# A change to a kernel

A Trainium2 kernel in Tile for eight cores. Each change is traced through the code before it is run; then its result is given, and at the end why.

## The inputs

From the reference program:

~~~python
kernel_name = 'mk_early_fusion_d1_tok_img1024_r4_a06761'
~~~

The reference program's inputs, by name, type and shape, before any split over the cores:

~~~text
x: bfloat16 [16, 3, 96, 96]
txt: bfloat16 [16, 77, 256]
L0_tok_ln1_g: bfloat16 [768]
L0_tok_ln1_b: bfloat16 [768]
L0_tok_W_proj: bfloat16 [768, 256]
L0_tok_b_proj: bfloat16 [256]
L0_tok_ln2_g: bfloat16 [256]
L0_tok_ln2_b: bfloat16 [256]
L0_tok_cls_token: bfloat16 [1, 1, 256]
L0_tok_pos_emb: bfloat16 [1, 37, 256]
L0_attn_w_attn: bfloat16 [768, 256]
L0_attn_w_proj: bfloat16 [256, 256]
L0_ffn_gate_w: bfloat16 [256, 8]
L0_ffn_w1: bfloat16 [8, 256, 1024]
L0_ffn_b1: bfloat16 [8, 1024]
L0_ffn_w2: bfloat16 [8, 1024, 256]
L0_ffn_b2: bfloat16 [8, 256]
~~~

## The kernel

This version passes the check below.

~~~python
import numpy as np
import ml_dtypes
import concourse.bass as bass
from concourse import mybir
from concourse.replica_groups import get_cc_xor_peer_info
BF = mybir.dt.bfloat16
F32 = mybir.dt.float32
F16 = mybir.dt.float16
U32 = mybir.dt.uint32
I32 = mybir.dt.int32
AF = mybir.ActivationFunctionType
ALU = mybir.AluOpType
AX = mybir.AxisListType
RANKS = ("core_a", "core_b", "hbm")
T = 114
CAP = 64
ZR = 101
NEG = -1.0e30
GROUP = [list(range(8))]
def input_shard_spec():
    return {
        "x": (RANKS, None, None, None),
        "txt": (RANKS, None, None),
    }
def _consts():
    n = np.arange(128)
    ident = np.eye(128, dtype=np.float32)
    mask = np.where(n[None, :] > n[:, None], NEG, 0.0).astype(np.float32)
    tri = (n[:, None] < n[None, :]).astype(np.float32)
    hm = (n[:, None] // 16 == np.arange(8)[None, :]).astype(np.float32)
    base = np.tile(float(CAP) * np.arange(8, dtype=np.float32), (128, 1))
    return np.concatenate([-ident, mask, tri, hm, base], 1)
def _slots():
    q, e, p = np.meshgrid(np.arange(4), np.arange(8), np.arange(16), indexing="ij")
    return (e * CAP + q * 16 + p).reshape(-1).astype(np.float16)[None].repeat(128, 0)
def kernel(tc, ins, outs):
    nc = tc.nc
    E = mybir.EngineType
    with tc.manual_schedule(engines={E.PE, E.DVE, E.Activation, E.SP}):
        _kernel(tc, nc, ins, outs)
def _kernel(tc, nc, ins, outs):
    V, S, P, PE = nc.vector, nc.scalar, nc.gpsimd, nc.tensor
    E = mybir.EngineType
    out = outs[0]
    g = {k[3:] if k.startswith("L0_") else k: v for k, v in ins.items()}
    cmat = _consts()
    cdram = nc.inline_tensor(cmat.astype(ml_dtypes.bfloat16), "cmat")
    e8_dram = nc.inline_tensor(np.arange(8, dtype=np.uint32)[None].repeat(128, 0), "e8c")
    io_dram = nc.inline_tensor(_slots(), "slotc")
    with tc.sbuf_pool(name="sb", bufs=1) as sb, tc.psum_pool(name="ps", bufs=7) as ps, tc.psum_pool(name="pd", bufs=1) as pd:
        def bank(shape, dt=F32):
            return ps.tile(shape, dt, name="bank", tag="bank")
        def row(ap):
            return ap.rearrange("(a d) -> a d", a=1)
        zero = sb.tile([128, 512], BF, name="zero")
        V.memset(zero[:], 0.0)
        ones = sb.tile([128, 128], BF, name="ones")
        V.memset(ones[:], 1.0)
        dummy = pd.tile([128, 512], F32, name="dummy")
        def warm(n, dep=None):
            for _ in range(n):
                rhs = zero[:] if dep is None else dep
                PE.matmul(dummy[0:128, 0 : rhs.free_size()], lhsT=zero[0 : rhs.partition_size(), 0:128], rhs=rhs, start=True, stop=True)
        x36 = sb.tile([36, 16, 6, 16], BF, name="x36")
        xw = sb.tile([36, 6, 16, 16], BF, name="xw")
        wt = sb.tile([128, 2, 3, 256], BF, name="wt")
        gb = sb.tile([128, 2, 2, 3], BF, name="gb")
        ident = sb.tile([128, 128], BF, name="ident")
        P.memset(ident[:], 1.0)
        P.affine_select(out=ident[:], in_=ident[:], pattern=[[1, 128]], compare_op=ALU.is_equal, fill=0.0, base=0, channel_multiplier=-1)
        epsT = sb.tile([128, 1], F32, name="epsT")
        P.memset(epsT[:], 1e-5)
        xc = sb.tile([128, 2, 3, 2, 64], BF, name="xc")
        xsq = sb.tile([128, 2, 3, 2, 64], BF, name="xsq")
        P.memset(xc[:], 0.0)
        P.memset(xsq[:], 0.0)
        wg = sb.tile([128, 2, 3, 256], F16, name="wg")
        hb = sb.tile([T, 2, 256], BF, name="hb")
        pb = sb.tile([T, 256], BF, name="pb")
        P.memset(pb[:], 0.0)
        cst = sb.tile([128, cmat.shape[1]], BF, name="cst")
        bpr = sb.tile([1, 256], BF, name="bpr")
        g2 = sb.tile([ZR, 256], BF, name="g2")
        wa = sb.tile([128, 6, 256], BF, name="wa")
        wp = sb.tile([128, 2, 256], BF, name="wp")
        gw = sb.tile([128, 2, 8], BF, name="gw")
        iota = sb.tile([T, 512], F16, name="iota")
        e8 = sb.tile([T, 8], U32, name="e8")
        b1n = sb.tile([8, 128], BF, name="b1n")
        b2r = sb.tile([1, 256], BF, name="b2r")
        w1 = sb.tile([128, 2, 1024], BF, name="w1")
        w2 = sb.tile([128, 8, 256], BF, name="w2")
        e01 = sb.tile([1, 2], BF, name="e01")
        P.memset(e01[:, 0:1], 0.0)
        P.memset(e01[:, 1:2], 1.0)
        S.preload_act_table_set("natural_log_exp_and_others")
        nc.sync.dma_start(out=x36[:].rearrange("p i w j -> p (i w j)"), in_=g["x"].rearrange("b c (h i) v -> (b c h) (i v)", i=16))
        nc.scalar.dma_start(out=gb[:, 0], in_=g["tok_ln1_g"].rearrange("(a p c) -> p a c", a=2, c=3))
        nc.sync.dma_start(out=wt[:].rearrange("p a c e -> p a (c e)"), in_=g["tok_W_proj"].rearrange("(a p c) e -> p a (c e)", a=2, c=3))
        nc.sync.dma_start(out=gb[:, 1], in_=g["tok_ln1_b"].rearrange("(a p c) -> p a c", a=2, c=3))
        nc.sync.dma_start(out=bpr[:], in_=row(g["tok_b_proj"]))
        nc.sync.dma_start(out=wa[:], in_=g["attn_w_attn"].rearrange("(j p) c -> p j c", p=128))
        nc.sync.dma_start(out=hb[37:T], in_=g["txt"].rearrange("b t d -> t b d"))
        nc.sync.dma_start(out=hb[0:1], in_=g["tok_cls_token"][0].unsqueeze(1).to_broadcast([1, 2, 256]))
        nc.sync.dma_start(out=hb[1:37], in_=g["tok_ln2_b"].rearrange("(a b d) -> a b d", a=1, b=1).to_broadcast([36, 2, 256]))
        nc.sync.dma_start(out=pb[0:37], in_=g["tok_pos_emb"][0])
        nc.sync.dma_start(out=g2[:], in_=row(g["tok_ln2_g"]).to_broadcast([ZR, 256]))
        nc.sync.dma_start(out=cst[:], in_=cdram[:, :])
        nc.sync.dma_start(out=wp[:], in_=g["attn_w_proj"].rearrange("(j p) c -> p j c", p=128))
        nc.sync.dma_start(out=gw[:], in_=g["ffn_gate_w"].rearrange("(k p) e -> p k e", p=128))
        nc.sync.dma_start(out=iota[:], in_=io_dram[0:T, :])
        nc.sync.dma_start(out=e8[:], in_=e8_dram[0:T, :])
        ex = bass.ds(nc.sync.partition_id(), 1)
        nc.sync.dma_start(out=b1n[:], in_=g["ffn_b1"][ex].rearrange("a (j p) -> (a j) p", p=128))
        nc.sync.dma_start(out=b2r[:], in_=g["ffn_b2"][ex])
        nc.sync.dma_start(out=w1[:], in_=g["ffn_w1"][ex].rearrange("a (k p) f -> p (a k) f", p=128))
        nc.sync.dma_start(out=w2[:], in_=g["ffn_w2"][ex].rearrange("a (k p) f -> p (a k) f", p=128))
        nident = cst[:, 0:128]
        mask = cst[:, 128:256]
        tri = cst[:, 256:384]
        hm = cst[:, 384:392]
        base = cst[:, 392:400]
        warm(7)
        xv = x36[:].rearrange("p i w j -> p w i j")
        V.tensor_copy(xw[:, 0:3], xv[:, 0:3])
        S.copy(xw[:, 3:5], xv[:, 3:5])
        P.tensor_copy(xw[:, 5:6], xv[:, 5:6])
        gf = sb.tile([128, 6], F32, name="gf")
        V.tensor_copy(gf[:], gb[:, 0].rearrange("p a c -> p (a c)"))
        xt_ps = [bank([128, 3, 2, 6, 6]) for _ in range(2)]
        for ih in range(2):
            for w in range(6):
                PE.matmul(
                    xt_ps[ih][:, :, :, :, w].rearrange("p c b h -> p b c h"),
                    lhsT=xw[:, w, ih * 8 : ih * 8 + 8, :].rearrange("p i j -> p (i j)"),
                    rhs=ident[0:36, 0:36].rearrange("p (b c h) -> p b c h", b=2, c=3),
                    start=True,
                    stop=True,
                )
        warm(2)
        def scale_w(eng, j):
            ih, c = j // 3, j % 3
            if eng is S:
                S.mul(wg[:, ih, c, :], wt[:, ih, c, :], gf[:, j : j + 1])
            else:
                V.tensor_scalar(wg[:, ih, c, :], wt[:, ih, c, :], gf[:, j : j + 1], None, op0=ALU.mult)
        def xin(t, ih):
            return t[:, ih].rearrange("p c b n -> p (c b) n")[:, :, 1:37], xt_ps[ih][:].rearrange("p c b h w -> p (c b) (h w)")
        scale_w(V, 0)
        V.tensor_copy(*xin(xc, 0))
        S.activation(*xin(xsq, 1), AF.Square)
        V.tensor_copy(*xin(xc, 1))
        S.activation(*xin(xsq, 0), AF.Square)
        for j in (1, 2, 3):
            scale_w(V, j)
        for j in (4, 5):
            scale_w(S, j)
        def tok(t, j):
            return t[:, j // 3, j % 3].rearrange("p b n -> p (b n)")[:, 0:ZR]
        su_ps = bank([ZR, 2])
        for j in range(6):
            PE.matmul(su_ps[:, 0:1], lhsT=tok(xc, j), rhs=ones[:, 0:1], start=(j == 0), stop=(j == 5))
        for j in range(6):
            PE.matmul(su_ps[:, 1:2], lhsT=tok(xsq, j), rhs=ones[:, 0:1], start=(j == 0), stop=(j == 5))
        z_ps = bank([ZR, 256])
        for j in range(6):
            PE.matmul(z_ps[:], lhsT=tok(xc, j), rhs=wg[:, j // 3, j % 3, :], start=(j == 0), stop=False)
        waT = sb.tile([128, 2, 768], BF, name="waT")
        def wa_t(half, c):
            t_ps = bank([128, 3, 128], BF)
            for jj in range(3):
                PE.transpose(t_ps[:, jj, :], wa[:, half * 3 + jj, c * 128 : c * 128 + 128], ident[:])
            return lambda: S.copy(waT[:, c, half * 384 : half * 384 + 384], t_ps[:].rearrange("p a b -> p (a b)"))
        gv_ps = bank([2, 256])
        for j in range(6):
            PE.matmul(gv_ps[:], lhsT=gb[:, :, j // 3, j % 3], rhs=wt[:, j // 3, j % 3, :], start=(j == 0), stop=False)
        PE.matmul(gv_ps[:], lhsT=e01[:], rhs=bpr[:], start=False, stop=True)
        wa_e = []
        st = sb.tile([ZR, 8], F32, name="st")
        sr = sb.tile([ZR, 2], F16, name="sr")
        var, vr0, l1, is2, nh1, s2 = (st[:, i : i + 1] for i in range(6))
        V.tensor_copy(st[:, 6:8], su_ps[:])
        V.tensor_tensor(s2, st[:, 6:7], st[:, 6:7], op=ALU.mult)
        V.tensor_scalar(sr[:, 0:1], st[:, 6:7], -1.0 / 768, None, op0=ALU.mult)
        V.scalar_tensor_tensor(vr0, s2, -1.0 / 768, st[:, 7:8], op0=ALU.mult, op1=ALU.add)
        V.tensor_scalar(var, vr0, 0.0, None, op0=ALU.max)
        S.activation(l1, var, AF.Ln, bias=epsT[0:ZR], scale=1.0 / 768)
        S.activation(sr[:, 1:2], l1, AF.Exp, scale=0.5)
        S.activation(is2, l1, AF.Exp, scale=-1.0)
        V.tensor_scalar(nh1, l1, -0.5, None, op0=ALU.mult)
        gv = sb.tile([2, 256], F16, name="gv")
        S.copy(gv[:], gv_ps[:])
        id16 = sb.tile([128, 128], F16, name="id16")
        P.tensor_copy(id16[:], ident[:])
        r_ps = bank([2, ZR], F16)
        PE.transpose(r_ps[:], sr[:], id16[0:ZR, 0:ZR])
        srT = sb.tile([2, ZR], F16, name="srT")
        V.tensor_copy(srT[:], r_ps[:])
        wa_e.append(wa_t(0, 0))
        wa_e.append(wa_t(0, 1))
        PE.matmul(z_ps[:], lhsT=srT[:], rhs=gv[:], start=False, stop=True)
        wa_e[0]()
        wa_e.append(wa_t(1, 0))
        wa_e.append(wa_t(1, 1))
        h = sb.tile([T, 2, 256], F32, name="h")
        P.tensor_tensor(h[:], hb[:], pb[:].unsqueeze(1).to_broadcast([T, 2, 256]), op=ALU.add)
        P.memset(g2[0:1], 0.0)
        P.memset(g2[64:65], 0.0)
        bs = sb.tile([ZR, 6], F32, name="bs")
        mv = sb.tile([ZR, 4], F32, name="mv")
        V.bn_stats(bs[:], z_ps[:])
        V.bn_aggr(mv[:, 0:2], bs[:])
        S.activation(mv[:, 2:3], mv[:, 1:2], AF.Ln, bias=epsT[0:ZR], scale=is2)
        S.activation(mv[:, 3:4], mv[:, 2:3], AF.Exp, scale=-0.5, bias=nh1)
        wa_e[1]()
        wa_e[2]()
        zg = sb.tile([ZR, 256], F32, name="zg")
        V.scalar_tensor_tensor(zg[:], z_ps[:], mv[:, 0:1], g2[:], op0=ALU.subtract, op1=ALU.mult)
        wpT = sb.tile([128, 2, 264], F16, name="wpT")
        wp_ps = bank([128, 2, 2, 128], BF)
        for c in range(2):
            for jj in range(2):
                PE.transpose(wp_ps[:, c, jj, :], wp[:, jj, c * 128 : c * 128 + 128], ident[:])
        cm_ps = bank([128, 8])
        for k in range(2):
            PE.matmul(cm_ps[:], lhsT=ones[:], rhs=gw[:, k, :], start=(k == 0), stop=(k == 1))
        gwc = sb.tile([128, 2, 8], F32, name="gwc")
        gwb = sb.tile([128, 2, 8], F16, name="gwb")
        for k in range(2):
            V.scalar_tensor_tensor(gwc[:, k, :], cm_ps[:], -1.0 / 256, gw[:, k, :], op0=ALU.mult, op1=ALU.add)
        xn = sb.tile([T, 2, 256], F16, name="xn")
        xnT = sb.tile([128, 2, 2, T], F16, name="xnT")
        lst = [(sb.tile([T, 6], F32, name=f"lb{b}"), sb.tile([T, 4], F32, name=f"lm{b}")) for b in range(2)]
        def add_h(b):
            V.scalar_tensor_tensor(h[0:37, b, :], zg[64 * b : 64 * b + 37, :], mv[64 * b : 64 * b + 37, 3:4], h[0:37, b, :], op0=ALU.mult, op1=ALU.add)
        def stats(b):
            V.bn_stats(lst[b][0][:], h[:, b, :])
        def aggr(b):
            V.bn_aggr(lst[b][1][:, 0:2], lst[b][0][:])
        def rstd(mm, n):
            S.activation(mm[:, 2:3], mm[:, 1:2], AF.Ln, bias=epsT[0:n], scale=1.0)
            S.activation(mm[:, 3:4], mm[:, 2:3], AF.Exp, scale=-0.5)
        hmx = sb.tile([128, 8, T], F16, name="hmx")
        P.tensor_copy(hmx[:], hm.unsqueeze(2).to_broadcast([128, 8, T]))
        id32 = sb.tile([128, 128], F32, name="id32")
        P.tensor_copy(id32[:], ident[:])
        own = [sb.tile([T, 256], BF, name=f"own{b}") for b in range(2)]
        allf = [sb.tile([T, 7, 256], BF, name=f"allf{b}") for b in range(2)]
        for b in range(2):
            P.memset(allf[b][:], 0.0)
        qT = sb.tile([128, 2, 2, T], F16, name="qT")
        kT = sb.tile([128, 2, 2, T], F16, name="kT")
        kx = sb.tile([128, 2, 2, 8, T], F16, name="kx")
        va = sb.tile([T, 2, 16, 17], F16, name="va")
        P.memset(va[:, :, :, 16:17], 1.0)
        hl = sb.tile([T, 2, 8], F32, name="hl")
        hT = sb.tile([128, 2, 2, T], F32, name="hT")
        def normed(b):
            V.tensor_scalar(xn[:, b, :], h[:, b, :], lst[b][1][:, 0:1], lst[b][1][:, 3:4], op0=ALU.subtract, op1=ALU.mult)
            t_ps = bank([128, 2, 128], F16)
            for c in range(2):
                PE.transpose(t_ps[:, c, 0:T], xn[:, b, c * 128 : c * 128 + 128], id16[0:T, 0:T])
            if b == 0:
                return lambda: V.tensor_copy(xnT[:, :, b, :], t_ps[:, :, 0:T])
            return lambda: S.copy(xnT[:, :, b, :], t_ps[:, :, 0:T])
        def h_t(b):
            t_ps = bank([128, 2, 128])
            for c in range(2):
                PE.transpose(t_ps[:, c, 0:T], h[:, b, c * 128 : c * 128 + 128], id32[0:T, 0:T])
            return lambda: S.copy(hT[:, b], t_ps[:, :, 0:T])
        def h_logits(b):
            l_ps = bank([T, 8])
            for c in range(2):
                PE.matmul(l_ps[:], lhsT=hT[:, b, c, :], rhs=gwc[:, c, :], start=(c == 0), stop=(c == 1))
            V.tensor_copy(hl[:, b, :], l_ps[:])
        def keys(b):
            k_ps = bank([128, 2, T])
            for hc in range(2):
                for c in range(2):
                    PE.matmul(k_ps[:, hc, :], lhsT=waT[:, c, 256 + hc * 128 : 384 + hc * 128], rhs=xnT[:, c, b], start=(c == 0), stop=(c == 1))
            S.copy(kT[:, b], k_ps[:])
        def queries(b):
            q_ps = bank([128, 2, T])
            for hc in range(2):
                for c in range(2):
                    PE.matmul(q_ps[:, hc, :], lhsT=waT[:, c, hc * 128 : hc * 128 + 128], rhs=xnT[:, c, b], start=(c == 0), stop=(c == 1))
            S.mul(qT[:, b], q_ps[:], 0.25)
        def values(b):
            v_ps = bank([T, 256])
            for c in range(2):
                PE.matmul(v_ps[:], lhsT=xnT[:, c, b, :], rhs=waT[:, c, 512:768], start=(c == 0), stop=(c == 1))
            S.copy(va[:, b, :, 0:16], v_ps[:].rearrange("p (h d) -> p h d", h=16))
        def mk_kx(b, hc, eng=V):
            eng.tensor_tensor(kx[:, b, hc], kT[:, b, hc].unsqueeze(1).to_broadcast([128, 8, T]), hmx[:], op=ALU.mult)
        warm(4)
        add_h(0)
        stats(0)
        aggr(0)
        add_h(1)
        rstd(lst[0][1], T)
        hT_e = h_t(0)
        warm(2)
        stats(1)
        wa_e[3]()
        xn_e = normed(0)
        aggr(1)
        rstd(lst[1][1], T)
        V.tensor_copy(gwb[:], gwc[:])
        hT_e()
        xn_e()
        warm(1)
        keys(0)
        xn_e = normed(1)
        xn_e()
        queries(0)
        hT_e = h_t(1)
        mk_kx(0, 0)
        keys(1)
        queries(1)
        mk_kx(0, 1)
        hT_e()
        mx = sb.tile([T, 2, 4, 4], BF, name="mx")
        pT = sb.tile([T, 2, 16, T], F16, name="pT")
        pM = sb.tile([T, 2, 16, T], F16, name="pM")
        on = sb.tile([T, 2, 256], F16, name="on")
        rec = sb.tile([T, 2, 16], F32, name="rec")
        oT = sb.tile([128, 2, 2, T], F16, name="oT")
        h2 = sb.tile([T, 2, 256], F32, name="h2")
        lg = sb.tile([T, 2, 8], F32, name="lg")
        o_ps = [None, None]
        jk = sb.tile([T, 4, T], BF, name="jk")
        def pass1(u):
            b, qd = u // 4, u % 4
            hc, e0 = qd // 2, (qd % 2) * 4
            s_ps = bank([T, 4, T])
            if u < 3:
                PE.matmul(s_ps[:], lhsT=ident[0:T, 0:T], rhs=mask[0:T, 0:T].unsqueeze(1).to_broadcast([T, 4, T]), start=True, stop=False)
            PE.matmul(s_ps[:], lhsT=qT[:, b, hc, :], rhs=kx[:, b, hc, e0 : e0 + 4, :], start=(u >= 3), stop=True)
            if u < 3:
                V.tensor_reduce(mx[:, b, qd, :], s_ps[:], axis=AX.X, op=ALU.max)
            else:
                for e in range(4):
                    V.tensor_tensor_reduce(jk[:, e, :], s_ps[:, e, :], mask[0:T, 0:T], scale=1.0, scalar=NEG, op0=ALU.add, op1=ALU.max, accum_out=mx[:, b, qd, e : e + 1])
        def pass2(u, parts=1, between=None):
            b, qd = u // 4, u % 4
            hc, e0, n = qd // 2, (qd % 2) * 4, 4 // parts
            for p in range(parts):
                st_ps = bank([T, n, T])
                for e in range(p * n, p * n + n):
                    PE.matmul(st_ps[:, e - p * n, :], lhsT=kx[:, b, hc, e0 + e, :], rhs=qT[:, b, hc, :], start=True, stop=False)
                    PE.matmul(st_ps[:, e - p * n, :], lhsT=mx[:, b, qd, e : e + 1].to_broadcast([T, T]), rhs=nident[0:T, 0:T], start=False, stop=True)
                sl = slice(qd * 4 + p * n, qd * 4 + p * n + n)
                S.activation(pT[:, b, sl, :], st_ps[:], AF.Exp)
                if p == 0 and between:
                    between()
                P.affine_select(out=pM[:, b, sl, :], in_=pT[:, b, sl, :], pattern=[[0, n], [1, T]], compare_op=ALU.is_ge, fill=0.0, base=0, channel_multiplier=-1)
        def pv(u):
            b, qd = u // 4, u % 4
            if qd == 0:
                o_ps[b] = bank([T, 16, 17])
            for e in range(4):
                hh = qd * 4 + e
                PE.matmul(o_ps[b][:, hh, :], lhsT=pM[:, b, hh, :], rhs=va[:, b, hh, :], start=True, stop=True)
        def norm(b):
            V.reciprocal(rec[:, b, :], o_ps[b][:, :, 16])
            V.tensor_tensor(on[:, b, :].rearrange("p (h d) -> p h d", h=16), o_ps[b][:, :, 0:16], rec[:, b, :].unsqueeze(2).to_broadcast([T, 16, 16]), op=ALU.mult)
        def o_t(b):
            t_ps = bank([128, 2, 128], F16)
            for c in range(2):
                PE.transpose(t_ps[:, c, 0:T], on[:, b, c * 128 : c * 128 + 128], id16[0:T, 0:T])
            S.copy(oT[:, b], t_ps[:, :, 0:T])
        def proj(b):
            y_ps = bank([T, 264])
            for c in range(2):
                PE.matmul(y_ps[:], lhsT=oT[:, b, c, :], rhs=wpT[:, c, :], start=(c == 0), stop=(c == 1))
            return y_ps
        pass1(0)
        mk_kx(1, 1, P)
        values(0)
        pass1(1)
        wg_ps = bank([128, 2, 8])
        for c in range(2):
            for k in range(2):
                PE.matmul(wg_ps[:, c, :], lhsT=wp[:, k, c * 128 : c * 128 + 128], rhs=gwb[:, k, :], start=(k == 0), stop=(k == 1))
        pass1(2)
        mk_kx(1, 0)
        S.copy(wpT[:, :, 0:256], wp_ps[:].rearrange("p c a b -> p c (a b)"))
        V.tensor_copy(wpT[:, :, 256:264], wg_ps[:])
        pass2(0)
        pass1(3)
        values(1)
        pass2(1)
        pass1(4)
        pass2(2)
        pass1(5)
        pv(0)
        pass2(3)
        pass1(6)
        pv(1)
        pass2(4)
        pass1(7)
        pv(2)
        pass2(5)
        pv(3)
        norm(0)
        pass2(6)
        pass2(7, 2, lambda: o_t(0))
        pv(4)
        h_logits(0)
        y0 = proj(0)
        pv(5)
        pv(6)
        bt_ps = bank([128, 8], BF)
        PE.transpose(bt_ps[:], b1n[:], ident[0:8, 0:8])
        b1 = sb.tile([128, 8], F32, name="b1")
        m8 = sb.tile([T, 2, 8], F32, name="m8")
        ix = sb.tile([T, 2, 8], U32, name="ix")
        oh = sb.tile([T, 2, 8], BF, name="oh")
        D = sb.tile([T, 2, 512], F16, name="D")
        Dr = sb.tile([T, 2, 512], F16, name="Dr")
        xn2 = sb.tile([T, 2, 256], F16, name="xn2")
        rk = sb.tile([T, 2], F32, name="rk")
        junk = sb.tile([T, 2, 8], F32, name="junk")
        pr = sb.tile([T, 2, 4], F32, name="pr")
        sm = [sb.tile([T, 4], F32, name=f"sm{b}") for b in range(2)]
        sbn = [sb.tile([T, 6], F32, name=f"sbn{b}") for b in range(2)]
        def route(b, y_ps):
            V.tensor_tensor(lg[:, b, :], y_ps[:, 256:264], hl[:, b, :], op=ALU.add)
            V.tensor_tensor(h2[:, b, :], y_ps[:, 0:256], h[:, b, :], op=ALU.add)
            V.max(m8[:, b, :], lg[:, b, :])
        def route2(b):
            V.bn_stats(sbn[b][:], h2[:, b, :])
            V.max_index(ix[:, b, :], m8[:, b, :], lg[:, b, :])
            V.bn_aggr(sm[b][:, 0:2], sbn[b][:])
            V.tensor_tensor(oh[:, b, :], e8[:], ix[:, b, 0:1].to_broadcast([T, 8]), op=ALU.is_equal)
            V.tensor_scalar(xn2[:, b, :], h2[:, b, :], sm[b][:, 0:1], None, op0=ALU.subtract)
            rstd(sm[b], T)
        def slots(b):
            c_ps = bank([T, 8])
            PE.matmul(c_ps[:], lhsT=ones[0:1, 0:T], rhs=base[0:1, :], start=True, stop=False)
            if b == 1:
                PE.matmul(c_ps[:], lhsT=ones[0:T, 0:T], rhs=oh[:, 0, :], start=False, stop=False)
            PE.matmul(c_ps[:], lhsT=tri[0:T, 0:T], rhs=oh[:, b, :], start=False, stop=True)
            V.scalar_tensor_tensor(junk[:, b, :], c_ps[:], 1.0, oh[:, b, :], op0=ALU.mult, op1=ALU.mult, accum_out=rk[:, b : b + 1])
            V.tensor_scalar(Dr[:, b, :], iota[:], rk[:, b : b + 1], sm[b][:, 3:4], op0=ALU.is_equal, op1=ALU.mult)
        def prob(b):
            V.scalar_tensor_tensor(pr[:, b, 0:1], m8[:, b, 0:1], -1.0, sm[b][:, 3:4], op0=ALU.mult, op1=ALU.mult)
            S.activation(junk[:, b, :], lg[:, b, :], AF.Exp, bias=pr[:, b, 0:1], scale=sm[b][:, 3:4], accum_out=pr[:, b, 1:2])
        xd = sb.tile([128, 8, 2, 4, 16], F16, name="xd")
        d_ps = [None, None]
        def dispatch(b):
            for c in range(2):
                if b == 0:
                    d_ps[c] = bank([128, 4, 8, 16])
                PE.matmul(d_ps[c][:], lhsT=xn2[:, b, c * 128 : c * 128 + 128], rhs=Dr[:, b, :], start=(b == 0), stop=(b == 1))
        U = sb.tile([128, 2, 4, T], F16, name="U")
        def u_t(b):
            u_ps = bank([128, 4, T], F16)
            for q in range(4):
                PE.transpose(u_ps[:, q, :], D[:, b, q * 128 : q * 128 + 128], id16[0:T, 0:T])
            return u_ps
        route(0, y0)
        pv(7)
        norm(1)
        h_logits(1)
        warm(1)
        o_t(1)
        route2(0)
        slots(0)
        P.tensor_scalar(D[:, 0, :], iota[:], rk[:, 0:1], None, op0=ALU.is_equal)
        y1 = proj(1)
        dispatch(0)
        route(1, y1)
        V.tensor_copy(b1[:], bt_ps[:])
        route2(1)
        prob(0)
        warm(2, xn2[:, 0, :])
        slots(1)
        warm(2)
        dispatch(1)
        for c in range(2):
            src = d_ps[c][:].rearrange("p q e s -> p e q s")
            if c == 0:
                V.tensor_copy(xd[:, :, c], src)
            else:
                S.copy(xd[:, :, c], src)
        prob(1)
        S.preload_act_table_set("gelu_and_others")
        ya = [bank([128, 256]) for _ in range(4)]
        for q in range(4):
            PE.matmul(ya[q][:], lhsT=ones[0:1, :], rhs=b2r[:], start=True, stop=False)
        warm(1, xd[:, :, 0])
        V.tensor_scalar(D[:, 1, :], iota[:], rk[:, 1:2], None, op0=ALU.is_equal)
        u_ps = [u_t(b) for b in range(2)]
        for b in range(2):
            V.tensor_copy(U[:, b], u_ps[b][:])
        n_ps = bank([1, 8])
        for b in range(2):
            PE.matmul(n_ps[:], lhsT=ones[0:T, 0:1], rhs=oh[:, b, :], start=(b == 0), stop=(b == 1))
        most = sb.tile([1, 1], I32, name="most")
        V.tensor_reduce(most[:], n_ps[:], axis=AX.X, op=ALU.max)
        for b in range(2):
            V.reciprocal(pr[:, b, 2:3], pr[:, b, 1:2])
        ov = out.rearrange("(r b) t d -> t b r d", b=2)
        xr = sb.tile([128, 8, 2, 64], F16, name="xr")
        yd = sb.tile([128, 4, 256], BF, name="yd")
        yr = sb.tile([128, 4, 256], BF, name="yr")
        with tc.collective(replica_groups=GROUP, shared_outs=[xr[:], yr[:], allf[0][:], allf[1][:]], sems=4) as cc:
            s1, s2, s3, s4 = cc.sems
            n1 = cc.remote_dma_broadcast_einops(
                xr[:].rearrange("p r k c -> p r (k c)"), xd[:].rearrange("p r k q c -> p r (k q c)"), remote_sem=s1, rearrange="R p S c -> S p R c"
            )
            cc.wait_inc(s1, n1, acquire=[xr[:]])
            hT2 = sb.tile([128, 8, 4, 8, 16], BF, name="hT2")
            warm(1)
            def second(f, q):
                PE.matmul(ya[q][:], lhsT=hT2[:, f, q].rearrange("a r p -> a (r p)"), rhs=w2[:, f, :], start=False, stop=(f == 7))
            for f in range(8):
                f_ps = bank([128, 8, 4, 16])
                for k in range(2):
                    PE.matmul(f_ps[:], lhsT=w1[:, k, f * 128 : f * 128 + 128], rhs=xr[:, :, k, :], start=(k == 0), stop=(k == 1))
                S.activation(hT2[:, f].rearrange("a q r p -> a r q p"), f_ps[:], AF.Gelu, bias=b1[:, f : f + 1])
                if f >= 2:
                    for q in range(4):
                        second(f - 2, q)
            for q in range(4):
                second(6, q)
                second(7, q)
                if q % 2 == 0:
                    V.tensor_copy(yd[:, q, :], ya[q][:])
                else:
                    S.copy(yd[:, q, :], ya[q][:])
            n2 = cc.remote_dma_broadcast_einops(yr[:], yd[:], remote_sem=s2, rearrange="R (S p) q c -> S (R p) q c")
            cc.wait_inc(s2, n2, acquire=[yr[:]])
            full = nc.values_load(most[0:1, 0:1], engines=[E.PE, E.DVE, E.Activation, E.SP, E.Pool], min_val=0, max_val=2 * T)
            with tc.If(full > CAP, preferred_fallthrough_block=False):
                fx = sb.tile([128, 2, 2, T], F16, name="fx")
                for b in range(2):
                    V.tensor_scalar(xn2[:, b, :], xn2[:, b, :], sm[b][:, 3:4], None, op0=ALU.mult)
                    t_ps = bank([128, 2, T], F16)
                    for c in range(2):
                        PE.transpose(t_ps[:, c, :], xn2[:, b, c * 128 : c * 128 + 128], id16[0:T, 0:T])
                    V.tensor_copy(fx[:, :, b], t_ps[:])
                fb1 = sb.tile([8, 128], BF, name="fb1")
                fb2 = sb.tile([1, 256], BF, name="fb2")
                fbt = sb.tile([128, 8], F32, name="fbt")
                fw1 = sb.tile([128, 2, 1024], BF, name="fw1")
                fw2 = sb.tile([128, 8, 256], BF, name="fw2")
                fh = sb.tile([128, 8, 2, T], BF, name="fh")
                co = sb.tile([T, 2], F32, name="co")
                ne = sb.tile([T, 1], F32, name="ne")
                ef = sb.tile([T, 2], F32, name="ef")
                V.tensor_copy(ef[:], ix[:, :, 0])
                V.memset(ne[:], 0.0)
                with tc.For_i(0, 8, 1) as e:
                    es = bass.ds(e, 1)
                    nc.sync.dma_start(out=fb1[:], in_=g["ffn_b1"][es].rearrange("a (j p) -> (a j) p", p=128))
                    nc.sync.dma_start(out=fb2[:], in_=g["ffn_b2"][es])
                    nc.sync.dma_start(out=fw1[:], in_=g["ffn_w1"][es].rearrange("a (k p) f -> p (a k) f", p=128))
                    nc.sync.dma_start(out=fw2[:], in_=g["ffn_w2"][es].rearrange("a (k p) f -> p (a k) f", p=128))
                    t_ps = bank([128, 8], BF)
                    PE.transpose(t_ps[:], fb1[:], ident[0:8, 0:8])
                    V.tensor_copy(fbt[:], t_ps[:])
                    for f in range(8):
                        f_ps = bank([128, 2, T])
                        for k in range(2):
                            PE.matmul(f_ps[:], lhsT=fw1[:, k, f * 128 : f * 128 + 128], rhs=fx[:, k], start=(k == 0), stop=(k == 1))
                        S.activation(fh[:, f], f_ps[:], AF.Gelu, bias=fbt[:, f : f + 1])
                    for b in range(2):
                        y_ps = bank([T, 256])
                        PE.matmul(y_ps[:], lhsT=ones[0:1, 0:T], rhs=fb2[:], start=True, stop=False)
                        for f in range(8):
                            PE.matmul(y_ps[:], lhsT=fh[:, f, b, :], rhs=fw2[:, f, :], start=False, stop=(f == 7))
                        V.tensor_scalar(co[:, b : b + 1], ef[:, b : b + 1], ne[:], pr[:, b, 2:3], op0=ALU.is_equal, op1=ALU.mult)
                        V.scalar_tensor_tensor(h2[:, b, :], y_ps[:], co[:, b : b + 1], h2[:, b, :], op0=ALU.mult, op1=ALU.add)
                    V.tensor_scalar(ne[:], ne[:], 1.0, None, op0=ALU.add)
                for b in range(2):
                    V.memset(pr[:, b, 2:3], 0.0)
            warm(5, hT2[:, 7])
            for b in range(2):
                c_ps = bank([T, 256])
                for q in range(4):
                    PE.matmul(c_ps[:], lhsT=U[:, b, q, :], rhs=yr[:, q, :], start=(q == 0), stop=(q == 3))
                V.scalar_tensor_tensor(own[b][:], c_ps[:], pr[:, b, 2:3], h2[:, b, :], op0=ALU.mult, op1=ALU.add)
                nc.sync.dma_start(out=ov[:, b, 0], in_=own[b][:])
            for arm in tc.SwitchCoreId([E.Pool], n=512):
                me = arm.logical % 8
                if me:
                    to = get_cc_xor_peer_info(arm.logical, me, node_id_4=arm.node_id_4)
                    for b, sem in enumerate((s3, s4)):
                        cc.remote_dma(allf[b][:, me - 1, :], own[b][:], remote_sem=sem, pid=to.peer_pid, routing_id=to.peer_routing_id, dma_engine_mask=to.peer_dma_mask)
                else:
                    masks = [get_cc_xor_peer_info(arm.logical ^ r, r, node_id_4=arm.node_id_4).peer_dma_mask for r in range(1, 8)]
                    for b, sem in enumerate((s3, s4)):
                        cc.wait_inc(sem, sum(m.bit_count() for m in masks), acquire=[allf[b][:]])
        nc.sync.dma_start(out=ov[:, 0, 1:8], in_=allf[0][:])
        nc.scalar.dma_start(out=ov[:, 1, 1:8], in_=allf[1][:])
~~~

## The check

Each version is built for the chip and then run in the instruction-level simulator with its race detector on. The run must end, and the outputs must be finite and agree with the reference within bounds. A version can fail by a data race, a semaphore race, a deadlock, NaN or inf, wrong values, a read of memory that it has not written, or a refusal by the build. The simulator fills memory that was never written with NaN and refuses most reads of bytes that still belong to an earlier tile. Tile gives a tile its slot at its first write; tiles of one tag take their slots in the order in which the code first writes them, while other ready work may be reordered; a deadlock over slots is found when the kernel is built.

## Change 1, to the kernel above

~~~diff
--- before.py
+++ after.py
@@ -13,7 +13,8 @@
 AX = mybir.AxisListType
 RANKS = ("core_a", "core_b", "hbm")
 T = 114
-CAP = 64
+SLOTS = 64
+CAP = 63
 ZR = 101
 NEG = -1.0e30
 GROUP = [list(range(8))]
@@ -28,11 +29,11 @@
     mask = np.where(n[None, :] > n[:, None], NEG, 0.0).astype(np.float32)
     tri = (n[:, None] < n[None, :]).astype(np.float32)
     hm = (n[:, None] // 16 == np.arange(8)[None, :]).astype(np.float32)
-    base = np.tile(float(CAP) * np.arange(8, dtype=np.float32), (128, 1))
+    base = np.tile(float(SLOTS) * np.arange(8, dtype=np.float32), (128, 1))
     return np.concatenate([-ident, mask, tri, hm, base], 1)
 def _slots():
     q, e, p = np.meshgrid(np.arange(4), np.arange(8), np.arange(16), indexing="ij")
-    return (e * CAP + q * 16 + p).reshape(-1).astype(np.float16)[None].repeat(128, 0)
+    return (e * SLOTS + q * 16 + p).reshape(-1).astype(np.float16)[None].repeat(128, 0)
 def kernel(tc, ins, outs):
     nc = tc.nc
     E = mybir.EngineType
@@ -245,6 +246,8 @@
         id32 = sb.tile([128, 128], F32, name="id32")
         P.tensor_copy(id32[:], ident[:])
         own = [sb.tile([T, 256], BF, name=f"own{b}") for b in range(2)]
+        yd = sb.tile([128, 4, 256], BF, name="yd")
+        P.memset(yd[:, 3, :], 0.0)
         allf = [sb.tile([T, 7, 256], BF, name=f"allf{b}") for b in range(2)]
         for b in range(2):
             P.memset(allf[b][:], 0.0)
@@ -462,13 +465,14 @@
         route(0, y0)
         pv(7)
         norm(1)
+        warm(3)
+        o_t(1)
         h_logits(1)
-        warm(1)
-        o_t(1)
         route2(0)
         slots(0)
         P.tensor_scalar(D[:, 0, :], iota[:], rk[:, 0:1], None, op0=ALU.is_equal)
         y1 = proj(1)
+        warm(2)
         dispatch(0)
         route(1, y1)
         V.tensor_copy(b1[:], bt_ps[:])
@@ -476,6 +480,8 @@
         prob(0)
         warm(2, xn2[:, 0, :])
         slots(1)
+        for b in range(2):
+            PE.matmul(d_ps[1][:, 3, :, 15], lhsT=ones[0:T, :], rhs=oh[:, b, :], start=False, stop=False)
         warm(2)
         dispatch(1)
         for c in range(2):
@@ -486,10 +492,10 @@
                 S.copy(xd[:, :, c], src)
         prob(1)
         S.preload_act_table_set("gelu_and_others")
-        ya = [bank([128, 256]) for _ in range(4)]
-        for q in range(4):
+        ya = [bank([128, 256]) for _ in range(3)]
+        for q in range(3):
             PE.matmul(ya[q][:], lhsT=ones[0:1, :], rhs=b2r[:], start=True, stop=False)
-        warm(1, xd[:, :, 0])
+        warm(4)
         V.tensor_scalar(D[:, 1, :], iota[:], rk[:, 1:2], None, op0=ALU.is_equal)
         u_ps = [u_t(b) for b in range(2)]
         for b in range(2):
@@ -503,7 +509,6 @@
             V.reciprocal(pr[:, b, 2:3], pr[:, b, 1:2])
         ov = out.rearrange("(r b) t d -> t b r d", b=2)
         xr = sb.tile([128, 8, 2, 64], F16, name="xr")
-        yd = sb.tile([128, 4, 256], BF, name="yd")
         yr = sb.tile([128, 4, 256], BF, name="yr")
         with tc.collective(replica_groups=GROUP, shared_outs=[xr[:], yr[:], allf[0][:], allf[1][:]], sems=4) as cc:
             s1, s2, s3, s4 = cc.sems
@@ -511,21 +516,38 @@
                 xr[:].rearrange("p r k c -> p r (k c)"), xd[:].rearrange("p r k q c -> p r (k q c)"), remote_sem=s1, rearrange="R p S c -> S p R c"
             )
             cc.wait_inc(s1, n1, acquire=[xr[:]])
-            hT2 = sb.tile([128, 8, 4, 8, 16], BF, name="hT2")
+            hT2 = sb.tile([128, 8, 3, 8, 16], BF, name="hT2")
+            big = sb.tile([1, 1], I32, name="big")
+            V.tensor_reduce(big[:], xr[0:1, :, 1, 63], axis=AX.X, op=ALU.max)
             warm(1)
             def second(f, q):
                 PE.matmul(ya[q][:], lhsT=hT2[:, f, q].rearrange("a r p -> a (r p)"), rhs=w2[:, f, :], start=False, stop=(f == 7))
             for f in range(8):
-                f_ps = bank([128, 8, 4, 16])
+                f_ps = bank([128, 8, 3, 16])
                 for k in range(2):
-                    PE.matmul(f_ps[:], lhsT=w1[:, k, f * 128 : f * 128 + 128], rhs=xr[:, :, k, :], start=(k == 0), stop=(k == 1))
+                    PE.matmul(f_ps[:], lhsT=w1[:, k, f * 128 : f * 128 + 128], rhs=xr[:, :, k, 0:48], start=(k == 0), stop=(k == 1))
                 S.activation(hT2[:, f].rearrange("a q r p -> a r q p"), f_ps[:], AF.Gelu, bias=b1[:, f : f + 1])
                 if f >= 2:
-                    for q in range(4):
+                    for q in range(3):
                         second(f - 2, q)
-            for q in range(4):
+            for q in range(3):
                 second(6, q)
                 second(7, q)
+            last = nc.values_load(big[0:1, 0:1], engines=[E.PE, E.DVE, E.Activation], min_val=0, max_val=1000)
+            with tc.If(last > 48, preferred_fallthrough_block=False):
+                hT3 = sb.tile([128, 8, 8, 16], BF, name="hT3")
+                f2 = [bank([128, 8, 16]) for _ in range(2)]
+                for f in range(8):
+                    f_ps = f2[f % 2]
+                    for k in range(2):
+                        PE.matmul(f_ps[:], lhsT=w1[:, k, f * 128 : f * 128 + 128], rhs=xr[:, :, k, 48:64], start=(k == 0), stop=(k == 1))
+                    S.activation(hT3[:, f], f_ps[:], AF.Gelu, bias=b1[:, f : f + 1])
+                y_ps = bank([128, 256])
+                PE.matmul(y_ps[:], lhsT=ones[0:1, :], rhs=b2r[:], start=True, stop=False)
+                for f in range(8):
+                    PE.matmul(y_ps[:], lhsT=hT3[:, f].rearrange("a r p -> a (r p)"), rhs=w2[:, f, :], start=False, stop=(f == 7))
+                V.tensor_copy(yd[:, 3, :], y_ps[:])
+            for q in range(3):
                 if q % 2 == 0:
                     V.tensor_copy(yd[:, q, :], ya[q][:])
                 else:
~~~

### Trace

1. The hunks, in diff order.
- Constants: `SLOTS = 64` becomes the slot pitch in `base` and `_slots()`. `CAP = 63` remains only in `full > CAP`.
- `yd` moves up, and `P.memset(yd[:, 3, :], 0.0)` is added.
- `o_t(1)` moves before `h_logits(1)`. `warm` counts change.
- Two matmuls add `oh` counts into `d_ps[1][:, 3, :, 15]`.
- `ya` drops from four banks to three. `warm(4)` replaces the warm that read `xd`.
- `hT2` has three quarters. `big` is reduced from `xr[0:1, :, 1, 63]`. The expert loop covers columns 0:48.
- A new `tc.If(last > 48)` computes quarter 3 with `hT3`, `f2` and `y_ps`, and writes `yd[:, 3, :]`.

2. Slot arithmetic. Expert e holds slots 64e to 64e+63. `iota` column (q,e,p) carries 64e+16q+p, and `rk` is 64e plus the token's rank. With 63 tokens the last rank is 62, so column q=3, p=15 belongs to no token. With 64 tokens rank 63 meets it, and `full > 63` is then true. The largest value, 511, is exact in F16, and the bf16 bases are multiples of 64 up to 448, also exact. The two thresholds meet without a gap.

3. The count matmul. lhsT `ones[0:T, :]` is 114x128 and `oh[:, b, :]` is 114x8, both bf16. The output is [128, 8] at a step of 16 fp32 words inside one 2 KiB bank. Does a start clear it, or does it land before the bank is started? `dispatch(0)` runs `start=(b == 0)` over all 512 columns earlier on PE. The two counts use `start=False`, as does `dispatch(1)`. The Trainium skill's PSUM page says such a matmul adds where the bit is set, and that matmuls complete in program order. `oh[:, 1]` is written in `route2(1)`, before `slots(1)` reads it. At (3,e,15) `Dr` is zero for up to 63 tokens, so the cell ends as 0 + count0 + count1 + 0.

4. Does the count arrive where `big` looks? `xd` is filled from `d_ps[1]` as "p q e s -> p e q s", so (q=3, s=15) is index 63 of k=1. The exchange "R p S c -> S p R c" gives core S, at `xr[:, R]`, source R's block for expert S. Thus `xr[0, R, 1, 63]` is source R's token count for this expert. Counts up to 228 are exact in F16. The read follows `cc.wait_inc(s1, n1, acquire=[xr[:]])`, and `xr` is not rewritten afterwards. The reduction is a maximum of F16 into I32, with no low-precision sum.

5. Is 48 the right threshold? A count of 48 uses ranks 0 to 47, all in q=0..2. A count of 49 uses rank 48, in q=3, and 49 > 48 takes the block. If any source needs q=3, the maximum over eight sources shows it. On overflow a token's normalized value is added to the cell: about 64 plus a few, still above 48. Spill into a neighbour's cell needs at least 128 tokens in one expert on one core; a non-negative maximum still comes as long as one core has no spill, and that sender recomputes its own tokens.

6. Does the count pollute results? As an activation it enters one column, slot 63. The matmul keeps columns separate, so only that slot's row of `yd[:, 3]` changes, and it stays finite. `U` comes from `D`, which is zero there up to 63 tokens. At 64 or more, `pr[:, b, 2:3]` is set to zero and `h2` already holds the exact expert sum, so finite times zero is harmless.

7. Who writes `yd[:, 3]` when the block is skipped? The Pool memset does, under the same tile that V and S fill for q=0..2. The broadcast sends all four quarters; `U` is zero for q=3 on every sender with at most 48 tokens for that expert and at most 63 for any other. When the block is taken, V writes after the memset by the tile dependency and before the broadcast that reads `yd`. The region is disjoint from q=0..2.

8. Banks, of seven under the tag. Around the dispatch tail: `d_ps` two, `ya` three, `u_ps` two, seven in all, and `d_ps` is released by the `xd` copies, earlier in V and S order. Previously `ya` made this eight, so the pressure falls. `bt_ps` is freed by the `b1` copy before. In the block: three `ya`, two `f2`, one `y_ps`, six. First trip f=0 writes `f2[0]`, f=1 `f2[1]`, f=2 rewrites `f2[0]` after S read it; f=7 ends on `f2[1]`. First writes come in creation order.

9. Does the order change cycle? `o_t(1)` needs `norm(1)`, ahead on V, and then S. `h_logits(1)` needs `hT[:, 1]`, copied long ago, and V's copy to `hl` follows `norm(1)`. `route(1)` still comes after both. `proj(1)` needs `oT[:, 1]`, now issued earlier. No wait points forward.

10. The new branch. Its body uses only PE, V and S, the three engines in `values_load`. Are its operands legal? rhs `xr[:, :, k, 48:64]` is 8x16, 128 columns, matching `f_ps`; `hT3[:, f]` flattens to 128; V copies PSUM to SBUF. In the main loop 8x48 = 384 columns match [8,3,16], inside one bank. SP and Pool stay outside the branch; the broadcast's dependency on a conditional write is left to Tile, whose deciding lines are not printed.

11. SBUF: `hT2` falls from 8192 to 6144 bytes per partition, `hT3` adds 2048, `yd` only moves, and `big` is one small tile. Growth is negligible.

12. Weighing: the riskiest new access is the count cell read by `big`; `start=(b == 0)` in `dispatch(0)` and the spare slot made by `CAP = 63` close it. The remaining doubt is the branch on three engines with a conditional writer of `yd`, where nothing printed shows a fault. The forecast is that the version passes.

Verdict before the run: it passes the check (chance of passing: 80 in 100).

### Result

The version passed the check.

## Why change 1 passed

A near version deadlocked:

~~~text
concourse.bass_interp.DeadlockException: Deadlock detected!
Tile bank_789 (needed by I-787, BassTileConditionalBlock from kernel.py::537) is waiting for a slot of tag 'bank' (without tag= or offset=, a tile's tag is its name) of pool 'ps' (bufs=7); only 3 of that tag's slots are held (by bank_678, bank_679, bank_680), but this control-flow block can't start until as many are free as its body uses.
If the tiles on a line above must be live at the same time, raise bufs= for their tag or give some of them another tag.
Core 0, ins I-832, InstTensorCopy from kernel.py::551 deadlocked waiting for instruction I-787, BassTileConditionalBlock from kernel.py::537 to start in instruction I-832
[cut]
~~~

From that version to this one:

~~~diff
--- before.py
+++ after.py
@@ -537,6 +537,7 @@
             with tc.If(last > 48, preferred_fallthrough_block=False):
                 hT3 = sb.tile([128, 8, 8, 16], BF, name="hT3")
+                f2 = [bank([128, 8, 16]) for _ in range(2)]
                 for f in range(8):
-                    f_ps = bank([128, 8, 16])
+                    f_ps = f2[f % 2]
                     for k in range(2):
                         PE.matmul(f_ps[:], lhsT=w1[:, k, f * 128 : f * 128 + 128], rhs=xr[:, :, k, 48:64], start=(k == 0), stop=(k == 1))
~~~

The place most likely to break is the slot demand of the new `tc.If(last > 48, ...)` body. By the message, a control-flow block cannot start until as many slots of a tag are free as its body uses. Pool `ps` has `bufs=7`, and three of the `bank` slots are held at that point, most likely the three `ya` tiles, whose copies to `yd` come after the block. So the body may use at most four.

The near version calls `f_ps = bank([128, 8, 16])` inside the loop over eight values of f, and then makes `y_ps`. That is nine `bank` tiles in one body. The message reports bank_789 waiting with only three slots held, while a later InstTensorCopy waits for the block to start; line 551, fourteen lines below the `tc.If` at 537, is `V.tensor_copy(yd[:, q, :], ya[q][:])`, one of the copies that would free `ya`. Block and copies then wait on each other.

This version makes `f2 = [bank([128, 8, 16]) for _ in range(2)]` and reuses `f2[f % 2]`. The body uses two plus `y_ps`, three tiles; with three held, that is six of seven. Reuse within a bank is ordered by Tile's dependencies: the f=2 matmul with `start=(k == 0)` waits for the Gelu read of f=0.

The skip path is kept finite by `P.memset(yd[:, 3, :], 0.0)`.

On a chip. No chip run of this version is shown, and a pass in the simulator leaves that open.

The trace in hindsight. The forecast was right. Step 8 decided it: three `ya`, two `f2` and one `y_ps` make six of seven. It counted correctly without stating that the block needs its whole demand free before it starts, a rule the message supplies.

Step 5 is false in "about 64 plus a few": on overflow the cell holds the core's whole count for that expert, 64 up to 228, plus that value. Its 128 tokens for a spill are right: the neighbour's slot 63 is rank 127, the 128th token. The outcome is unchanged.

Step 10 rested on builder lines not printed; the pass settles that doubt for the simulator only, and only on the paths that ran. The overflow paths of steps 5 and 6 are not shown to have run.

To carry over. When a Tile conditional block is added while tiles of a tag are held across it, add the held slots to the tiles of that tag that the body makes, once per trip of a Python loop; a sum within `bufs` is safe. A larger sum is not always a deadlock: the `tc.If(full > CAP, ...)` body makes more than seven `bank` tiles and builds, with no `bank` tile held across it.
